# Graph attention with residual and layer norm, by leading adjacency entries

A Trainium2 kernel in Tile, and a series of changes to it. Each change is traced through the code, then its result is given.

`leading_rows` treats every softmax row as one-hot, which holds when its largest adjacency entry leads by more than the scores can make up. Over 32 steps the SP queue streams adjacency blocks of 128 rows; VectorE takes segment maxima and their positions, GpSimd gathers the leading segment and then the x row, and TensorE turns that row, multiplies it by the head-averaged W and, for most blocks, adds x in PSUM, before ScalarE, VectorE and GpSimd normalise into `hold`. `hold` carries W in blocks 16 to 31 until x is loaded over it. `test` compares each row's lead with `lead_by`, a bound made of the largest row norm and the head vectors, and blocks with a failing row are computed again by the full softmax in `general`. Tile places the semaphores from the order of accesses in the code, and pool slots limit how far the stages run ahead.

## The reference

~~~python
import numpy as np
import jax
import jax.numpy as jnp
def _softmax(x, axis=-1):
    return jax.nn.softmax(x, axis=axis)
def _gelu(x):
    return jax.nn.gelu(x, approximate=True)
def _silu(x):
    return jax.nn.silu(x)
def _sigmoid(x):
    return jax.nn.sigmoid(x)
def _layernorm(x, axis=-1, eps=1e-5):
    m = jnp.mean(x, axis=axis, keepdims=True)
    v = jnp.var(x, axis=axis, keepdims=True)
    return (x - m) / jnp.sqrt(v + eps)
def _scatter_add(tgt, idx, src, axis=0):
    return tgt.at[idx].add(src)
def _segment_sum(src, seg, n):
    return jax.ops.segment_sum(src, seg, n)
kernel_name = 'mk_adj_resnorm_d1_adj_512_30ed13'
def setup_inputs(seed: int = 0):
    np.random.seed(seed)
    _w = jnp.asarray
    def _rec_inputs():
        import jax
        import jax.numpy as jnp
        _gk = jax.random.key(seed)
        x = -0.0002928 + 1 * jax.random.normal(jax.random.fold_in(_gk, 1), (4096, 512), jnp.float32)
        _w = (1.0 + jnp.arange(4096, dtype=jnp.float32)) ** -0.5
        _w = _w / _w.mean()
        _pij = jnp.clip(0.00390625 * _w[:, None] * _w[None, :], 0.0, 1.0)
        _a = jax.random.uniform(jax.random.fold_in(_gk, 2), (4096, 4096)) < _pij
        _a = jnp.logical_or(_a, jnp.eye(4096, dtype=bool))
        _af = _a.astype(jnp.float32)
        _af = _af * jax.random.uniform(jax.random.fold_in(_gk, 3), (4096, 4096), jnp.float32, 0.05, 1e+09)
        adj = _af
        return x, adj
    x, adj = _rec_inputs()
    def _L0_gnn_setup():
        import jax, jax.numpy as jnp
        import numpy as np
        N_HEADS = 4
        N_HIDDEN = 512
        SLOPE = 0.01
        NEG = -1000000000.0
        key = jax.random.key(seed)
        k1, k2, k3, k4 = jax.random.split(key, 4)
        N, F_IN = (8192, 512)
        h = jax.random.normal(k1, (N, F_IN), dtype=jnp.float32)
        W = jax.random.normal(k2, (F_IN, N_HIDDEN * N_HEADS), dtype=jnp.float32) * 0.05
        a = jax.random.normal(k3, (N_HEADS, 2 * N_HIDDEN, 1), dtype=jnp.float32) * 0.05
        adj_mat = jnp.where(jax.random.uniform(k4, (N, N)) < 0.01, 0.0, NEG).astype(jnp.float32)
        return {'h': h, 'adj_mat': adj_mat, 'W': W, 'a': a}
    _L0_gnn_all = _L0_gnn_setup()
    _L0_gnn_in = {k: v for k, v in _L0_gnn_all.items() if k in ('W', 'a', )}
    del _L0_gnn_all
    return {
        "x": x,
        "adj": adj,
        "L0_gnn_W": _L0_gnn_in["W"],
        "L0_gnn_a": _L0_gnn_in["a"],
    }
def reference(x, adj, L0_gnn_W, L0_gnn_a):
    import jax
    import jax.numpy as jnp
    def _L0_gnn_ref(h, adj_mat, W, a):
        import jax, jax.numpy as jnp
        import numpy as np
        N_HEADS = 4
        N_HIDDEN = 512
        SLOPE = 0.01
        NEG = -1000000000.0
        N = h.shape[0]
        ht = (h @ W).reshape(N, N_HEADS, N_HIDDEN).transpose(1, 0, 2)
        a_src = a[:, :N_HIDDEN, 0]
        a_dst = a[:, N_HIDDEN:, 0]
        src = jnp.einsum('hnd,hd->hn', ht, a_src)
        dst = jnp.einsum('hnd,hd->hn', ht, a_dst)
        e = jax.nn.leaky_relu(src[:, :, None] + dst[:, None, :], SLOPE) + adj_mat[None]
        att = jax.nn.softmax(e, axis=-1)
        h_prime = jnp.einsum('hij,hjd->hid', att, ht)
        return h_prime.mean(axis=0)
    x = _layernorm(x + _L0_gnn_ref(x, adj, L0_gnn_W, L0_gnn_a), axis=-1)
    return x
~~~

## The kernel

This version passes the check below.

~~~python
from contextlib import ExitStack
import concourse.bass as bass
import concourse.tile as tile
from concourse import mybir
from concourse.bass import ds, ts
from concourse.masks import make_identity
from concourse._compat import with_exitstack
F32 = mybir.dt.float32
U32 = mybir.dt.uint32
I32 = mybir.dt.int32
AF = mybir.ActivationFunctionType
OP = mybir.AluOpType
AX = mybir.AxisListType
SLOPE = 0.01
EPS = 1e-5
LOWEST = -3.4028234663852886e38
HINTED = tuple(getattr(mybir.EngineType, name) for name in ("PE", "Activation", "DVE", "Pool"))
P = 128
C = 512
E = 32
E_EARLY = 16
EARLY = 18
@with_exitstack
def gat_resnorm_kernel(
    ctx: ExitStack,
    tc: tile.TileContext,
    x: bass.AP,
    adj: bass.AP,
    W: bass.AP,
    a: bass.AP,
    out: bass.AP,
):
    nc = tc.nc
    N, D = x.shape
    H = a.shape[0]
    KB = D // P
    NB = N // P
    ctx.enter_context(tc.manual_schedule())
    keep = ctx.enter_context(tc.tile_pool(name="keep", bufs=1))
    ident = keep.tile([P, P], F32, name="ident")
    v = keep.tile([P, KB, 2 * H], F32, name="v")
    n_bad = keep.tile([1, NB], I32, name="n_bad")
    any_bad = keep.tile([1, 1], I32, name="any_bad")
    leading_rows(tc, x, adj, W, a, out, ident, v, n_bad, any_bad)
    flag = nc.values_load(any_bad[0:1, 0:1], min_val=0, max_val=N)
    with tc.If(flag > 0, preferred_fallthrough_block=True, label="general"):
        general(tc, x, adj, W, out, ident, v, n_bad)
@with_exitstack
def leading_rows(ctx, tc, x, adj, W, a, out, ident, v, n_bad, any_bad):
    nc = tc.nc
    N, D = x.shape
    H = a.shape[0]
    KB, NB, S = D // P, N // P, N // E
    S_EARLY = N // E_EARLY
    AHEAD = 5
    Q = 4
    PIECES = 4
    LATE = NB - Q
    BEHIND = LATE - Q
    once = ctx.enter_context(tc.tile_pool(name="once", bufs=1))
    adj_pool = ctx.enter_context(tc.tile_pool(name="adj_pool", bufs=AHEAD + 1))
    y_pool = ctx.enter_context(tc.tile_pool(name="y_pool", bufs=4))
    lead_pool = ctx.enter_context(tc.tile_pool(name="lead_pool", bufs=2 * Q + 1))
    small = ctx.enter_context(tc.tile_pool(name="small", bufs=5))
    rows = ctx.enter_context(tc.tile_pool(name="rows", bufs=2))
    psum = ctx.enter_context(tc.tile_pool(name="psum", bufs=4, space=bass.MemoryType.PSUM))
    adj_rows = adj.rearrange("(p nb) m -> nb p m", nb=NB)
    adj_segs = adj.rearrange("n (s e) -> (n s) e", e=E)
    adj_segs_early = adj.rearrange("n (s e) -> (n s) e", e=E_EARLY)
    x_rows = x.rearrange("(p nb) d -> p nb d", nb=NB)
    out_rows = out.rearrange("(p nb) d -> p nb d", nb=NB)
    w_blocks = W.rearrange("(p kb) (h d) -> p (kb h) d", p=P, h=H)
    once.tile([P, 24], F32, name="pad")
    hold = once.tile([P, NB, D], F32, name="hold")
    w_at = NB - KB * H
    w_sum = once.tile([P, KB, D], F32, name="w_sum")
    a_rows = once.tile([2 * H, D], F32, name="a_rows")
    once.tile([P, 32], F32, name="pad_end")
    adj_t = {}
    def pieces(ib):
        return PIECES if ib == NB - 1 else 2 if ib >= LATE else 1
    def load_adj(ib):
        if 0 <= ib < NB:
            t = adj_t[ib] = adj_pool.tile([P, N], F32, name="adj_t")
            n = pieces(ib)
            for k in range(n):
                nc.sync.dma_start(t[:, ts(k, N // n)], adj_rows[ib][:, ts(k, N // n)])
    def load_x(lo, n):
        nc.sync.dma_start(hold[:, ds(lo, n), :], x_rows[:, ds(lo, n), :])
    def load_w(kb, n):
        nc.sync.dma_start(hold[:, ds(w_at + kb * H, n * H), :], w_blocks[:, ds(kb * H, n * H), :])
    load_adj(0)
    for s in range(2):
        for h in range(0, H, H // 2):
            nc.scalar.dma_start(
                a_rows[ds(s * H + h, H // 2), :], a[ds(h, H // 2), ts(s, D), :].rearrange("h d o -> h (d o)")
            )
    for kb in range(0, KB, 2):
        load_w(kb, 2)
        load_adj(kb // 2 + 1)
    for ib in range(KB // 2 + 1, AHEAD):
        load_adj(ib)
    load_x(0, Q)
    make_identity(nc, ident)
    first = once.tile([P, NB], U32, name="first")
    nc.gpsimd.iota(first[:, :EARLY], pattern=[[S_EARLY, EARLY]], base=0, channel_multiplier=NB * S_EARLY)
    nc.gpsimd.iota(first[:, EARLY:], pattern=[[S, NB - EARLY]], base=EARLY * S, channel_multiplier=NB * S)
    ones = once.tile([P, P], F32, name="ones")
    nc.gpsimd.memset(ones, 1.0)
    width = once.tile([P, 2], U32, name="width")
    nc.gpsimd.iota(width, pattern=[[E_EARLY - E, 2]], base=E, channel_multiplier=0)
    power = once.tile([P, 3], F32, name="power")
    nc.gpsimd.memset(power, -0.5)
    eps = once.tile([P, 1], F32, name="eps")
    nc.gpsimd.memset(eps, EPS)
    top = once.tile([P, NB, 8], F32, name="top")
    inner = once.tile([P, NB, 8], F32, name="inner")
    xx = once.tile([P, NB], F32, name="xx")
    nm = once.tile([P, NB], F32, name="nm")
    sd = once.tile([P, NB], F32, name="sd")
    lead_by = once.tile([P, 1], F32, name="lead_by")
    seg_of, at_of, lead_of, y_t, yt_of, o_ps = {}, {}, {}, {}, {}, {}
    def segment_maxima(ib, lo, hi):
        e = E_EARLY if ib < EARLY else E
        if lo == 0:
            seg_of[ib] = small.tile([P, N // e], F32, name=f"seg{e}", bufs=2)
        n = max(pieces(ib), 2)
        for k in range(lo * n // PIECES, hi * n // PIECES):
            nc.vector.tensor_reduce(
                seg_of[ib][:, ts(k, N // e // n)],
                adj_t[ib][:, ts(k, N // n)].rearrange("p (s e) -> p s e", e=e), axis=AX.X, op=OP.max,
            )
    def find_segment(ib):
        seg = seg_of.pop(ib)
        nc.vector.max(out=top[:, ib, :], in_=seg)
        at = at_of[ib] = small.tile([P, 8], U32, name="at")
        nc.vector.max_index(at, top[:, ib, :], seg)
        if ib < NB - 1:
            fetch_segment(ib)
    def fetch_segment(ib):
        at = at_of.pop(ib)
        row = small.tile([P, 1], U32, name="row")
        nc.gpsimd.tensor_tensor(row, at[:, 0:1], first[:, ib : ib + 1], op=OP.add)
        early = ib < EARLY
        if early:
            lead = lead_pool.tile([P, E_EARLY], F32, name="lead_early", bufs=8)
        else:
            lead = lead_pool.tile([P, E], F32, name="lead")
        nc.gpsimd.indirect_dma_start(
            out=lead, out_offset=None, in_=adj_segs_early if early else adj_segs,
            in_offset=bass.IndirectOffsetOnAxis(ap=row[:, :1], axis=0),
        )
        lead_of[ib] = lead
        if ib < NB - 1:
            start = at_of[ib] = small.tile([P, 1], U32, name="start")
            nc.gpsimd.tensor_tensor(start, at[:, 0:1], width[:, int(early) : int(early) + 1], op=OP.mult)
    def gather_rows(ib, col):
        y = y_t[ib] = y_pool.tile([P, D], F32, name="y")
        nc.gpsimd.indirect_dma_start(
            out=y, out_offset=None, in_=x,
            in_offset=bass.IndirectOffsetOnAxis(ap=col[:, :1], axis=0),
        )
    def find_inner(ib):
        nc.vector.max(out=inner[:, ib, :], in_=lead_of[ib])
    def find_column(ib):
        if ib < BEHIND:
            find_inner(ib)
        within = small.tile([P, 8], U32, name="within")
        nc.vector.max_index(within, top[:, ib, :], lead_of[ib])
        col = small.tile([P, 1], U32, name="col")
        nc.gpsimd.tensor_tensor(col, at_of.pop(ib), within[:, 0:1], op=OP.add)
        gather_rows(ib, col)
    def find_column_in_row(ib):
        col = small.tile([P, 8], U32, name="col")
        nc.vector.max_index(col, top[:, ib, :], adj_t[ib])
        gather_rows(ib, col)
    def turn(ib):
        y = y_t.pop(ib)
        tp = psum.tile([P, KB, P], F32, name="tp", bufs=2)
        for kb in range(KB):
            nc.tensor.transpose(tp[:, kb, :], y[:, ds(kb, P, KB)], ident)
        yt = yt_of[ib] = rows.tile([P, KB, P], F32, name="yt")
        nc.scalar.copy(yt, tp)
    def residual(ib):
        start = ib not in o_ps
        if start:
            o_ps[ib] = psum.tile([P, D], F32, name="o")
        nc.tensor.matmul(o_ps[ib], ident, hold[:, ib, :], start=start, stop=False)
    def products(ib, lo=0, hi=KB):
        start = ib not in o_ps
        if start:
            o_ps[ib] = psum.tile([P, D], F32, name="o")
        for kb in range(lo, hi):
            nc.tensor.matmul(
                o_ps[ib], yt_of[ib][:, kb, :], w_sum[:, kb, :],
                start=(start and kb == 0), stop=(kb == KB - 1),
            )
    def row_norm(ib):
        sq = rows.tile([P, D], F32, name="sq")
        nc.scalar.activation(sq, hold[:, ib, :], AF.Square, accum_out=xx[:, ib : ib + 1])
    def put_by(ib):
        if ib == BEHIND:
            o_ps["by"] = adj_pool.tile([P, N // D, D], F32, name="adj_t")
        nc.scalar.copy(o_ps["by"][:, ib - BEHIND, :], o_ps.pop(ib))
    def add_x(engine, ib):
        o = o_ps[ib] = o_ps["by"][:, ib - BEHIND, :]
        engine.tensor_add(o, o, hold[:, ib, :])
    def stats(ib):
        o, i = o_ps[ib], slice(ib, ib + 1)
        sq = rows.tile([P, D], F32, name="sq")
        nc.scalar.activation(sq, o, AF.Identity, scale=-1.0 / D, accum_out=nm[:, i])
        sq = rows.tile([P, D], F32, name="sq")
        nc.scalar.activation(sq, o, AF.Square, bias=nm[:, i], accum_out=sd[:, i])
    def rstd(i):
        nc.gpsimd.tensor_scalar(sd[:, i], sd[:, i], 1.0 / D, EPS, op0=OP.mult, op1=OP.add)
        nc.gpsimd.tensor_tensor(sd[:, i], sd[:, i], power[:, : i.stop - i.start], op=OP.pow)
        nc.gpsimd.tensor_mul(nm[:, i], nm[:, i], sd[:, i])
    def finish(ib):
        i = slice(ib, ib + 1)
        nc.scalar.activation(hold[:, ib, :], o_ps.pop(ib), AF.Identity, bias=nm[:, i], scale=sd[:, i])
    def residual_in_halves(ib):
        o_ps[ib] = [psum.tile([P, D // 2], F32, name="o") for _ in range(2)]
        for k, o in enumerate(o_ps[ib]):
            nc.tensor.matmul(o, ident, hold[:, ib, ts(k, D // 2)], start=True, stop=False)
    def products_of_half(ib, k):
        for kb in range(KB):
            nc.tensor.matmul(
                o_ps[ib][k], yt_of[ib][:, kb, :], w_sum[:, kb, ts(k, D // 2)],
                start=False, stop=(kb == KB - 1),
            )
    mean_var, rt = {}, {}
    def moments(ib):
        if ib < NB - 1:
            st = small.tile([P, nc.vector.BN_STATS_DIM], F32, name="st", bufs=2)
            nc.vector.bn_stats(st, o_ps[ib])
        else:
            st = halves_st
        mv = mean_var[ib] = small.tile([P, nc.vector.BN_AGGR_DIM], F32, name="mv", bufs=3)
        nc.vector.bn_aggr(mv, st)
        r = rt[ib] = sd[:, ib : ib + 1]
        nc.scalar.activation(r, mv[:, 1:2], AF.Sqrt, bias=eps)
    def factor(ib, shift=False):
        nc.vector.reciprocal(rt[ib], rt[ib])
        if shift:
            nc.vector.scalar_tensor_tensor(
                nm[:, ib : ib + 1], mean_var[ib][:, 0:1], -1.0, rt[ib], op0=OP.mult, op1=OP.mult
            )
    def normalise(ib, o, columns=slice(0, D)):
        nc.vector.tensor_scalar(
            hold[:, ib, columns], o, mean_var[ib][:, 0:1], rt[ib], op0=OP.subtract, op1=OP.mult
        )
    halves_st = once.tile([P, 2, nc.vector.BN_STATS_DIM], F32, name="halves_st")
    def stats_of_half(ib, k):
        nc.vector.bn_stats(halves_st[:, k, :], o_ps[ib][k])
    def finish_in_halves(ib):
        halves, i = o_ps.pop(ib), slice(ib, ib + 1)
        normalise(ib, halves[0], slice(0, D // 2))
        nc.scalar.activation(hold[:, ib, D // 2 :], halves[1], AF.Identity, bias=nm[:, i], scale=sd[:, i])
    def store(queue, lo, n):
        queue.dma_start(out_rows[:, ds(lo, n), :], hold[:, ds(lo, n), :])
    def mean_of_heads(kb):
        o = psum.tile([P, D], F32, name="o")
        for h in range(H):
            nc.tensor.matmul(o, ident, hold[:, w_at + kb * H + h, :], start=(h == 0), stop=(h == H - 1))
        nc.scalar.activation(w_sum[:, kb, :], o, AF.Copy, scale=1.0 / H)
    at_d = once.tile([P, KB, 2 * H], F32, name="at_d")
    vn = once.tile([P, 1], F32, name="vn")
    pv = psum.tile([P, KB, 2 * H], F32, name="pv", bufs=1)
    def turn_a():
        tp = psum.tile([P, KB, P], F32, name="tp", bufs=2)
        for k in range(KB):
            nc.tensor.transpose(tp[:, k, : 2 * H], a_rows[:, ts(k, P)], ident[: 2 * H, : 2 * H])
        nc.scalar.copy(at_d, tp[:, :, : 2 * H])
    def turn_w(kb, h):
        tp = psum.tile([P, KB, P], F32, name="tp", bufs=2)
        for k in range(KB):
            nc.tensor.transpose(tp[:, k, :], hold[:, w_at + kb * H + h, ts(k, P)], ident)
        wt = rows.tile([P, KB, P], F32, name="wt")
        nc.scalar.copy(wt, tp)
        return wt
    def head_vector(kb, h, wt):
        for k in range(KB):
            nc.tensor.matmul(
                pv[:, kb, h : 2 * H : H], wt[:, k, :], at_d[:, k, h : 2 * H : H],
                start=(k == 0), stop=(k == KB - 1),
            )
    def head_norms():
        nc.vector.tensor_copy(v, pv)
        vv = once.tile([P, KB, 2 * H], F32, name="vv")
        nc.vector.tensor_mul(vv, v, v)
        pn = psum.tile([P, KB, 2 * H], F32, name="px", bufs=1)
        nc.tensor.matmul(pn, ones, vv, start=True, stop=True)
        n2 = once.tile([P, 2 * H], F32, name="n2")
        nc.vector.tensor_reduce(n2, pn.rearrange("p k c -> p c k"), axis=AX.X, op=OP.add)
        nc.scalar.activation(n2, n2, AF.Sqrt)
        both = once.tile([P, H], F32, name="both")
        nc.vector.tensor_add(both, n2[:, :H], n2[:, H:])
        nc.vector.tensor_reduce(vn, both, axis=AX.X, op=OP.max)
    xg = once.tile([1, 1], F32, name="xg")
    of_bound = {}
    def bound(part):
        if part == 0:
            xm = once.tile([P, 1], F32, name="xm")
            nc.vector.tensor_reduce(xm, xx, axis=AX.X, op=OP.max)
            px = of_bound[0] = psum.tile([1, P], F32, name="px", bufs=1)
            nc.tensor.transpose(px, xm, ident)
        elif part == 1:
            nc.vector.tensor_reduce(xg, of_bound[0], axis=AX.X, op=OP.max)
        elif part == 2:
            pb = of_bound[2] = psum.tile([P, 1], F32, name="px", bufs=1)
            nc.tensor.matmul(pb, ones[0:1, :], xg, start=True, stop=True)
        else:
            nc.vector.tensor_mul(lead_by, of_bound[2], vn)
            nc.vector.tensor_scalar(lead_by, lead_by, 1.05, 110.0, op0=OP.mult, op1=OP.add)
    gap = once.tile([P, NB], F32, name="gap")
    def test():
        a1 = top[:, :, 0]
        nc.vector.tensor_tensor(gap, top[:, :, 1], inner[:, :, 1], op=OP.max)
        size = once.tile([P, NB], F32, name="size")
        nc.vector.scalar_tensor_tensor(size, a1, -1.0, a1, op0=OP.mult, op1=OP.max)
        nc.vector.tensor_sub(gap, a1, gap)
        nc.vector.tensor_scalar(size, size, -(2.0 ** -22), lead_by, op0=OP.mult, op1=OP.subtract)
        nc.vector.scalar_tensor_tensor(gap, gap, 0.9999, size, op0=OP.mult, op1=OP.add)
        nc.vector.tensor_scalar(gap, gap, 0.0, None, op0=OP.is_gt)
    def count():
        pg = psum.tile([1, NB], F32, name="px", bufs=1)
        nc.tensor.matmul(pg, ones[:, 0:1], gap, start=True, stop=True)
        return pg
    def report(pg):
        nc.vector.tensor_scalar(n_bad, pg, -1.0, float(P), op0=OP.mult, op1=OP.add)
        total = once.tile([1, 1], F32, name="total")
        nc.vector.tensor_reduce(total, pg, axis=AX.X, op=OP.add)
        nc.vector.tensor_scalar(any_bad, total, -1.0, float(N), op0=OP.mult, op1=OP.add)
    x_at = {Q - 1: (Q, 2 * Q), 3 * Q - 1: (3 * Q, Q), 4 * Q - 1: (4 * Q, 2 * Q)}
    vectors = [(kb, h) for kb in range(KB) for h in range(H)]
    vectors_at = {t: 2 if t < 3 else 1 for t in range(1, 15)}
    COLUMN, PROJECT, STATS, FINISH = 2, 3, 4, 6
    for t in range(NB):
        if t == NB // 2:
            tc.mark_branch_hint_location("general", engines=HINTED)
        if t in x_at:
            load_x(*x_at[t])
        if t + AHEAD == NB - 1:
            load_x(LATE, Q)
        load_adj(t + AHEAD)
        middle = 1 if t == NB - 1 else 2
        segment_maxima(t, 0, middle)
        if t >= COLUMN:
            find_column(t - COLUMN)
        segment_maxima(t, middle, PIECES)
        pair = FINISH <= t < BEHIND + FINISH and t % 2 == 0
        if pair:
            rstd(slice(t - FINISH, t - FINISH + 2))
        if t == NB - 1:
            for ib in (BEHIND, BEHIND + 2):
                load_x(ib, 2)
        find_segment(t)
        if t < 2:
            mean_of_heads(t)
        elif t == 2:
            mean_of_heads(2)
            mean_of_heads(3)
        if t == 0:
            turn_a()
        turned = [(*vectors[0], turn_w(*vectors.pop(0))) for _ in range(vectors_at.get(t, 0))]
        if t == 16:
            head_norms()
        ib = t - PROJECT
        if t == NB - 1:
            for late in range(LATE, NB):
                row_norm(late)
        if t == NB - 2:
            residual(LATE)
            residual(LATE + 1)
        if ib >= 0:
            turn(ib)
            if ib > BEHIND:
                products(ib - 1, KB - 1, KB)
            if ib < BEHIND:
                residual(ib)
        for some in turned:
            head_vector(*some)
        if ib >= 0:
            products(ib, 0, KB if ib < BEHIND else KB - 1)
        if t >= BEHIND + STATS:
            put_by(t - STATS)
        elif t >= STATS:
            stats(t - STATS)
            row_norm(t - STATS)
        if pair:
            finish(t - FINISH)
            finish(t - FINISH + 1)
    for ib in range(BEHIND, LATE):
        row_norm(ib)
    nc.scalar.activation(xx, xx, AF.Sqrt)
    for ib in range(0, 2 * Q, Q):
        store(nc.sync, ib, Q)
    for ib in range(2 * Q, 4 * Q, 2):
        store(nc.sync, ib, 2)
    for ib in range(4 * Q, BEHIND, Q):
        store(nc.sync, ib, Q)
    add_x(nc.gpsimd, BEHIND)
    find_column(NB - 2)
    fetch_segment(NB - 1)
    add_x(nc.gpsimd, BEHIND + 1)
    find_column_in_row(NB - 1)
    add_x(nc.gpsimd, BEHIND + 2)
    products(LATE, KB - 1, KB)
    turn(NB - 3)
    residual_in_halves(NB - 1)
    products(NB - 3, 0, 1)
    stats(BEHIND)
    bound(0)
    moments(LATE)
    bound(1)
    products(NB - 3, 1, KB - 1)
    bound(2)
    stats(BEHIND + 1)
    factor(LATE)
    normalise(LATE, o_ps.pop(LATE))
    for ib in range(BEHIND, NB):
        find_inner(ib)
    bound(3)
    test()
    turn(NB - 2)
    stats(BEHIND + 2)
    rstd(slice(BEHIND, BEHIND + 3))
    products(NB - 3, KB - 1, KB)
    pg = count()
    products(NB - 2, 0, KB - 1)
    report(pg)
    moments(NB - 3)
    factor(NB - 3)
    normalise(NB - 3, o_ps.pop(NB - 3))
    turn(NB - 1)
    products(NB - 2, KB - 1, KB)
    add_x(nc.vector, LATE - 1)
    finish(BEHIND)
    finish(BEHIND + 1)
    moments(LATE - 1)
    finish(BEHIND + 2)
    products_of_half(NB - 1, 0)
    products_of_half(NB - 1, 1)
    nc.vector.tensor_add(hold[:, NB - 2, :], o_ps[NB - 2], hold[:, NB - 2, :])
    o_ps[NB - 2] = hold[:, NB - 2, :]
    moments(NB - 2)
    factor(LATE - 1, shift=True)
    finish(LATE - 1)
    stats_of_half(NB - 1, 0)
    factor(NB - 2)
    normalise(NB - 2, o_ps.pop(NB - 2))
    stats_of_half(NB - 1, 1)
    moments(NB - 1)
    factor(NB - 1, shift=True)
    finish_in_halves(NB - 1)
    for ib, n in ((LATE, 2), (BEHIND, 2), (BEHIND + 2, 2), (NB - 2, 1)):
        store(nc.sync, ib, n)
    store(nc.sync, NB - 1, 1)
@with_exitstack
def general(ctx, tc, x, adj, W, out, ident, v, n_bad):
    nc = tc.nc
    N, D = x.shape
    KB, NB, NCH, Q = D // P, N // P, N // C, C // P
    H = v.shape[2] // 2
    const = ctx.enter_context(tc.tile_pool(name="const", bufs=1))
    x_sb = const.tile([P, NB, D], F32, name="x_sb")
    dst_b = const.tile([P, H, N], F32, name="dst_b")
    src = const.tile([P, NB, H], F32, name="src")
    w_sb = const.tile([P, KB, H * D], F32, name="w_sb")
    x_blocks = x.rearrange("(nb p) d -> p nb d", p=P)
    w_blocks = W.rearrange("(kb p) m -> p kb m", p=P)
    with ExitStack() as pre:
        sd_all = pre.enter_context(tc.tile_pool(name="all", bufs=1)).tile([2 * H, N], F32, name="sd_all")
        two = pre.enter_context(tc.tile_pool(name="two", bufs=2))
        pps = pre.enter_context(tc.tile_pool(name="pps", bufs=2, space=bass.MemoryType.PSUM))
        for g in range(NCH):
            nc.gpsimd.dma_start(x_sb[:, ts(g, Q), :], x_blocks[:, ts(g, Q), :])
        for kb in range(KB):
            nc.gpsimd.dma_start(w_sb[:, kb, :], w_blocks[:, kb, :])
        for g in range(NCH):
            xT = two.tile([P, KB, C], F32, name="xT")
            for q in range(Q):
                ps = pps.tile([P, KB, P], F32, name="ps_x")
                for kb in range(KB):
                    nc.tensor.transpose(ps[:, kb, :], x_sb[:, g * Q + q, ds(kb, P, KB)], ident)
                nc.scalar.copy(xT[:, :, ts(q, P)], ps)
            ps = pps.tile([2 * H, C], F32, name="ps_sd")
            for kb in range(KB):
                nc.tensor.matmul(ps, v[:, kb, :], xT[:, kb, :], start=(kb == 0), stop=(kb == KB - 1))
            sd = sd_all[:, ts(g, C)]
            nc.vector.tensor_copy(sd, ps)
            for h in range(H):
                pb = pps.tile([P, C], F32, name="ps_b")
                one_hot = ident[: 2 * H, H + h : H + h + 1].to_broadcast([2 * H, P])
                nc.tensor.matmul(pb, one_hot, sd, start=True, stop=True)
                nc.vector.tensor_copy(dst_b[:, h, ts(g, C)], pb)
        for g in range(NCH):
            pt = pps.tile([P, Q, 2 * H], F32, name="ps_s")
            for q in range(Q):
                rows_of = sd_all[:, ds(g * Q + q, P, NB)]
                nc.tensor.transpose(pt[:, q, :], rows_of, ident[: 2 * H, : 2 * H])
            nc.vector.tensor_copy(src[:, ts(g, Q), :], pt[:, :, :H])
    score = ctx.enter_context(tc.tile_pool(name="score", bufs=1))
    turned = ctx.enter_context(tc.tile_pool(name="turned", bufs=2))
    stat = ctx.enter_context(tc.tile_pool(name="stat", bufs=2))
    psum = ctx.enter_context(tc.tile_pool(name="psum_g", bufs=2, space=bass.MemoryType.PSUM))
    def block(ib):
        src_i = stat.tile([P, H], F32, name="src_i", bufs=1)
        nc.vector.tensor_copy(src_i, src[:, ds(ib, 1), :].rearrange("p o h -> p (o h)"))
        held = psum.tile([P, D], F32, name="o_ps", bufs=1)
        adj_t = score.tile([P, N], F32, name="adj_g")
        nc.gpsimd.dma_start(adj_t, adj[ds(ib, P, NB), :])
        for h in range(H):
            s = score.tile([P, N], F32, name="s")
            nc.scalar.activation(s, dst_b[:, h, :], AF.Identity, bias=src_i[:, h : h + 1])
            nc.vector.scalar_tensor_tensor(s, s, SLOPE, s, op0=OP.mult, op1=OP.max)
            m = stat.tile([P, 1], F32, name="m")
            nc.vector.tensor_tensor_reduce(
                out=s, in0=s, in1=adj_t, scale=1.0, scalar=LOWEST, op0=OP.add, op1=OP.max, accum_out=m
            )
            nc.vector.tensor_scalar_mul(m, m, -1.0)
            z = stat.tile([P, 1], F32, name="z")
            nc.scalar.activation(s, s, AF.Exp, bias=m, accum_out=z)
            y_ps = psum.tile([P, D], F32, name="y_ps")
            for c in range(NCH):
                ps = psum.tile([P, Q, P], F32, name="pt_ps")
                for q in range(Q):
                    nc.tensor.transpose(ps[:, q, :], s[:, ds(c * C + q * P, P)], ident)
                pt = turned.tile([P, Q, P], F32, name="pt")
                (nc.scalar.copy if c % 2 else nc.vector.tensor_copy)(pt, ps)
                for q in range(Q):
                    nc.tensor.matmul(
                        y_ps, pt[:, q, :], x_sb[:, c * Q + q, :],
                        start=(c == 0 and q == 0), stop=(c == NCH - 1 and q == Q - 1),
                    )
            nc.vector.tensor_scalar_mul(z, z, float(H))
            nc.vector.reciprocal(z, z)
            y = turned.tile([P, D], F32, name="y_g")
            nc.vector.tensor_scalar_mul(y, y_ps, z)
            ps = psum.tile([P, Q, P], F32, name="pt_ps")
            for q in range(Q):
                nc.tensor.transpose(ps[:, q, :], y[:, ts(q, P)], ident)
            yt = turned.tile([P, KB, P], F32, name="pt")
            nc.scalar.copy(yt, ps)
            for kb in range(KB):
                nc.tensor.matmul(
                    held, yt[:, kb, :], w_sb[:, kb, ts(h, D)],
                    start=(h == 0 and kb == 0), stop=(h == H - 1 and kb == KB - 1),
                )
        r = turned.tile([P, D], F32, name="y_g")
        nc.gpsimd.dma_start(r, x[ds(ib, P, NB), :])
        nc.vector.tensor_add(r, r, held)
        st = stat.tile([P, nc.vector.BN_STATS_DIM], F32, name="st_g")
        nc.vector.bn_stats(st, r)
        mv = stat.tile([P, nc.vector.BN_AGGR_DIM], F32, name="mv_g")
        nc.vector.bn_aggr(mv, st)
        sd = stat.tile([P, 1], F32, name="sd_g")
        nc.vector.tensor_scalar_add(sd, mv[:, 1:2], EPS)
        nc.scalar.activation(sd, sd, AF.Sqrt)
        nc.vector.reciprocal(sd, sd)
        nc.vector.tensor_scalar(r, r, mv[:, 0:1], sd, op0=OP.subtract, op1=OP.mult)
        nc.gpsimd.dma_start(out[ds(ib, P, NB), :], r)
    with tc.For_i(0, NB, 1) as ib:
        of_block = stat.tile([1, 1], I32, name="of_block", bufs=1)
        nc.vector.tensor_copy(of_block, n_bad[0:1, ds(ib, 1)])
        here = nc.values_load(of_block[0:1, 0:1], min_val=0, max_val=P)
        with tc.If(here > 0):
            block(ib)
_INS = ['x', 'adj', 'L0_gnn_W', 'L0_gnn_a']
_OUTS = [((4096, 512), 'float32')]
def kernel(**inputs):
    import numpy as _np
    import concourse.bacc as _bacc
    import concourse.tile as _tile
    from concourse import mybir as _mybir
    from concourse.bass_utils import run_bass_kernel_spmd as _run
    nc = _bacc.Bacc("TRN2", target_bir_lowering=False, num_devices=1)
    arrays, args = {}, []
    for name in _INS:
        a = _np.ascontiguousarray(inputs[name])
        arrays[f"in_{name}_dram"] = a
        args.append(nc.dram_tensor(f"in_{name}_dram", a.shape, _mybir.dt.from_np(a.dtype), kind="ExternalInput").ap())
    for i, (shape, dtype) in enumerate(_OUTS):
        dt = _mybir.dt.from_np(_np.dtype(dtype))
        args.append(nc.dram_tensor(f"out_{i}_dram", shape, dt, kind="ExternalOutput").ap())
    with _tile.TileContext(nc) as tc:
        gat_resnorm_kernel(tc, *args)
    r = _run(nc, [arrays], core_ids=[0])
    got = tuple(r.results[0][f"out_{i}_dram"] for i in range(len(_OUTS)))
    return got[0]
~~~

## The check

Each version is built for the chip and then run in the instruction-level simulator with its race detector on. The run must end, and the outputs must be finite and agree with the reference within bounds. A version can fail by a data race (a PSUM bank conflict among them), a semaphore race, a deadlock, NaN or inf, wrong values, a read of memory that it has not written, or a refusal by the build. The simulator fills memory that was never written with NaN and refuses most reads of bytes that still belong to an earlier tile. Tile gives a tile its slot at its first write; tiles of one tag take their slots in the order in which the code first writes them, while other ready work may be reordered; a deadlock over slots is found when the kernel is built.

## Change 1, to the kernel above

~~~diff
--- before.py
+++ after.py
@@ -331,7 +331,7 @@
         total = once.tile([1, 1], F32, name="total")
         nc.vector.tensor_reduce(total, pg, axis=AX.X, op=OP.add)
         nc.vector.tensor_scalar(any_bad, total, -1.0, float(N), op0=OP.mult, op1=OP.add)
-    x_at = {Q - 1: (Q, 2 * Q), 3 * Q - 1: (3 * Q, Q), 4 * Q - 1: (4 * Q, 2 * Q)}
+    x_at = {lo - 1: (lo, Q) for lo in range(Q, BEHIND, Q)}
     vectors = [(kb, h) for kb in range(KB) for h in range(H)]
     vectors_at = {t: 2 if t < 3 else 1 for t in range(1, 15)}
     COLUMN, PROJECT, STATS, FINISH = 2, 3, 4, 6
@@ -340,8 +340,6 @@
             tc.mark_branch_hint_location("general", engines=HINTED)
         if t in x_at:
             load_x(*x_at[t])
-        if t + AHEAD == NB - 1:
-            load_x(LATE, Q)
         load_adj(t + AHEAD)
         middle = 1 if t == NB - 1 else 2
         segment_maxima(t, 0, middle)
@@ -352,8 +350,8 @@
         if pair:
             rstd(slice(t - FINISH, t - FINISH + 2))
         if t == NB - 1:
-            for ib in (BEHIND, BEHIND + 2):
-                load_x(ib, 2)
+            for ib, n in ((BEHIND, 2), (LATE, Q), (BEHIND + 2, 2)):
+                load_x(ib, n)
         find_segment(t)
         if t < 2:
             mean_of_heads(t)
~~~

The change loads x into hold in five groups of Q blocks during the loop and moves the load of the blocks from LATE on to the last step. Two things are to be checked: whether turn_w and mean_of_heads have read every W row of hold before load_x overwrites it, and whether hold contains x for LATE and LATE + 1 when residual reads them at t == NB - 2.

`w_at = NB - KB * H` is 16, so the W rows of (kb, h) lie in `hold` block 16 + 4·kb + h. `mean_of_heads` reads all sixteen blocks at t = 0, 1 and 2. `vectors_at` issues two `turn_w` calls at t = 1 and at t = 2 and one at each of t = 3 to 14. `x_at` now loads blocks 4, 8, 12, 16 and 20 onward at t = 3, 7, 11, 15 and 19. The first W block is overwritten at t = 15, after its last read, and `residual(ib)` follows at t = ib + 3. This place holds.

At t = 30 `residual(LATE)` and `residual(LATE + 1)` multiply `ident` by `hold` blocks 28 and 29. The only load of x into them now stands at t = 31. Until then they contain W for kb = 3, h = 0 and 1, and Tile makes the later load wait for these reads.

Both PSUM groups therefore open with W entries of size 0.05 in place of x of size 1. `products` adds the projection, no later line adds x, and `normalise` writes rows 32p + 28 and 32p + 29 without their residual.

Verdict: it gives wrong values.

Result: the version gave wrong values.

~~~text
output 0 (4096, 512): relative error 2.529e-01 (under 2e-2 is asked for); farthest at (2781, 253): -0.8600776195526123 for 3.396172046661377
~~~

## Change 2, to the kernel above

~~~diff
--- before.py
+++ after.py
@@ -203,8 +203,8 @@
             o_ps["by"] = adj_pool.tile([P, N // D, D], F32, name="adj_t")
         nc.scalar.copy(o_ps["by"][:, ib - BEHIND, :], o_ps.pop(ib))
     def add_x(engine, ib):
-        o = o_ps[ib] = o_ps["by"][:, ib - BEHIND, :]
-        engine.tensor_add(o, o, hold[:, ib, :])
+        engine.tensor_add(hold[:, ib, :], hold[:, ib, :], o_ps["by"][:, ib - BEHIND, :])
+        o_ps[ib] = hold[:, ib, :]
     def stats(ib):
         o, i = o_ps[ib], slice(ib, ib + 1)
         sq = rows.tile([P, D], F32, name="sq")
@@ -306,6 +306,7 @@
             nc.tensor.transpose(px, xm, ident)
         elif part == 1:
             nc.vector.tensor_reduce(xg, of_bound[0], axis=AX.X, op=OP.max)
+            nc.scalar.activation(xg, xg, AF.Sqrt)
         elif part == 2:
             pb = of_bound[2] = psum.tile([P, 1], F32, name="px", bufs=1)
             nc.tensor.matmul(pb, ones[0:1, :], xg, start=True, stop=True)
~~~

The change makes add_x accumulate into hold instead of the put-by buffer and adds a square root of xg inside bound. Two things are to be checked: whether lead_by still bounds the score spread, given the square root already taken of xx, and whether row_norm reads x from hold[:, BEHIND] through hold[:, LATE - 1] before add_x overwrites those blocks.

After the loop `nc.scalar.activation(xx, xx, AF.Sqrt)` turns sums of squares into norms, so `xg` is already the largest norm, and the added line takes the root of that norm. The Cauchy-Schwarz bound is lost for general inputs. For these inputs a row of x has 512 unit normals, so the largest norm is about 25 and its root 5. W and a have entries of 0.05, so each head vector has norm about 1.28 and `vn` is about 2.6. `lead_by` is about 5 · 2.6 · 1.05 + 110 = 124, while the scores spread over at most 1.01 · 25 · 2.6 = 66. A row that passes `test` keeps a lead of at least 58, and weights of e^-58 vanish.

`load_x` brings blocks 24 to 27 at t = 31. `for ib in range(BEHIND, LATE):` calls `row_norm` on them directly after the loop, ahead of `add_x(nc.gpsimd, BEHIND)`, so Tile makes each overwrite wait for that read. `residual` in the loop is called only for `ib < BEHIND` and for blocks 28 and 29. `stats`, `moments` and the elementwise in-place `finish` then read the sum from `hold`, as they need.

Verdict: it passes the check.

Result: the version passed the check.

## Change 3, to the kernel above

~~~diff
--- before.py
+++ after.py
@@ -19,7 +19,9 @@
 C = 512
 E = 32
 E_EARLY = 16
+E_LAST = 64
 EARLY = 18
+LAST = 4
 @with_exitstack
 def gat_resnorm_kernel(
     ctx: ExitStack,
@@ -50,8 +52,7 @@
     nc = tc.nc
     N, D = x.shape
     H = a.shape[0]
-    KB, NB, S = D // P, N // P, N // E
-    S_EARLY = N // E_EARLY
+    KB, NB = D // P, N // P
     AHEAD = 5
     Q = 4
     PIECES = 4
@@ -60,13 +61,14 @@
     once = ctx.enter_context(tc.tile_pool(name="once", bufs=1))
     adj_pool = ctx.enter_context(tc.tile_pool(name="adj_pool", bufs=AHEAD + 1))
     y_pool = ctx.enter_context(tc.tile_pool(name="y_pool", bufs=4))
-    lead_pool = ctx.enter_context(tc.tile_pool(name="lead_pool", bufs=2 * Q + 1))
+    lead_pool = ctx.enter_context(tc.tile_pool(name="lead_pool", bufs=1))
+    LEADS = (8, 8, LAST)
     small = ctx.enter_context(tc.tile_pool(name="small", bufs=5))
     rows = ctx.enter_context(tc.tile_pool(name="rows", bufs=2))
     psum = ctx.enter_context(tc.tile_pool(name="psum", bufs=4, space=bass.MemoryType.PSUM))
     adj_rows = adj.rearrange("(p nb) m -> nb p m", nb=NB)
-    adj_segs = adj.rearrange("n (s e) -> (n s) e", e=E)
-    adj_segs_early = adj.rearrange("n (s e) -> (n s) e", e=E_EARLY)
+    spans = ((E_EARLY, 0, EARLY), (E, EARLY, NB - LAST), (E_LAST, NB - LAST, NB))
+    adj_segs = {e: adj.rearrange("n (s e) -> (n s) e", e=e) for e, _, _ in spans}
     x_rows = x.rearrange("(p nb) d -> p nb d", nb=NB)
     out_rows = out.rearrange("(p nb) d -> p nb d", nb=NB)
     w_blocks = W.rearrange("(p kb) (h d) -> p (kb h) d", p=P, h=H)
@@ -103,12 +105,15 @@
     load_x(0, Q)
     make_identity(nc, ident)
     first = once.tile([P, NB], U32, name="first")
-    nc.gpsimd.iota(first[:, :EARLY], pattern=[[S_EARLY, EARLY]], base=0, channel_multiplier=NB * S_EARLY)
-    nc.gpsimd.iota(first[:, EARLY:], pattern=[[S, NB - EARLY]], base=EARLY * S, channel_multiplier=NB * S)
+    for e, lo, hi in spans:
+        nc.gpsimd.iota(
+            first[:, lo:hi], pattern=[[N // e, hi - lo]], base=lo * N // e, channel_multiplier=NB * N // e
+        )
     ones = once.tile([P, P], F32, name="ones")
     nc.gpsimd.memset(ones, 1.0)
-    width = once.tile([P, 2], U32, name="width")
-    nc.gpsimd.iota(width, pattern=[[E_EARLY - E, 2]], base=E, channel_multiplier=0)
+    width = once.tile([P, len(spans)], U32, name="width")
+    for k, (e, _, _) in enumerate(spans):
+        nc.gpsimd.iota(width[:, k : k + 1], pattern=[[0, 1]], base=e, channel_multiplier=0)
     power = once.tile([P, 3], F32, name="power")
     nc.gpsimd.memset(power, -0.5)
     eps = once.tile([P, 1], F32, name="eps")
@@ -119,9 +124,11 @@
     nm = once.tile([P, NB], F32, name="nm")
     sd = once.tile([P, NB], F32, name="sd")
     lead_by = once.tile([P, 1], F32, name="lead_by")
+    def span_of(ib):
+        return next(k for k, (_, lo, hi) in enumerate(spans) if lo <= ib < hi)
     seg_of, at_of, lead_of, y_t, yt_of, o_ps = {}, {}, {}, {}, {}, {}
     def segment_maxima(ib, lo, hi):
-        e = E_EARLY if ib < EARLY else E
+        e = spans[span_of(ib)][0]
         if lo == 0:
             seg_of[ib] = small.tile([P, N // e], F32, name=f"seg{e}", bufs=2)
         n = max(pieces(ib), 2)
@@ -141,19 +148,17 @@
         at = at_of.pop(ib)
         row = small.tile([P, 1], U32, name="row")
         nc.gpsimd.tensor_tensor(row, at[:, 0:1], first[:, ib : ib + 1], op=OP.add)
-        early = ib < EARLY
-        if early:
-            lead = lead_pool.tile([P, E_EARLY], F32, name="lead_early", bufs=8)
-        else:
-            lead = lead_pool.tile([P, E], F32, name="lead")
+        k = span_of(ib)
+        e = spans[k][0]
+        lead = lead_pool.tile([P, e], F32, name=f"lead{e}", bufs=LEADS[k])
         nc.gpsimd.indirect_dma_start(
-            out=lead, out_offset=None, in_=adj_segs_early if early else adj_segs,
+            out=lead, out_offset=None, in_=adj_segs[e],
             in_offset=bass.IndirectOffsetOnAxis(ap=row[:, :1], axis=0),
         )
         lead_of[ib] = lead
         if ib < NB - 1:
             start = at_of[ib] = small.tile([P, 1], U32, name="start")
-            nc.gpsimd.tensor_tensor(start, at[:, 0:1], width[:, int(early) : int(early) + 1], op=OP.mult)
+            nc.gpsimd.tensor_tensor(start, at[:, 0:1], width[:, k : k + 1], op=OP.mult)
     def gather_rows(ib, col):
         y = y_t[ib] = y_pool.tile([P, D], F32, name="y")
         nc.gpsimd.indirect_dma_start(
@@ -405,47 +410,50 @@
     add_x(nc.gpsimd, BEHIND + 1)
     find_column_in_row(NB - 1)
     add_x(nc.gpsimd, BEHIND + 2)
+    residual(LATE)
     products(LATE, KB - 1, KB)
+    residual_in_halves(NB - 1)
     turn(NB - 3)
-    residual_in_halves(NB - 1)
-    products(NB - 3, 0, 1)
+    residual(NB - 3)
+    products(NB - 3, 0, KB - 1)
+    row_norm(NB - 2)
+    row_norm(NB - 1)
+    moments(LATE)
+    for ib in range(BEHIND, NB):
+        find_inner(ib)
+    bound(0)
+    products(NB - 3, KB - 1, KB)
     stats(BEHIND)
-    bound(0)
-    moments(LATE)
-    bound(1)
-    products(NB - 3, 1, KB - 1)
-    bound(2)
-    stats(BEHIND + 1)
     factor(LATE)
     normalise(LATE, o_ps.pop(LATE))
-    for ib in range(BEHIND, NB):
-        find_inner(ib)
+    bound(1)
+    turn(NB - 2)
+    bound(2)
+    add_x(nc.vector, LATE - 1)
+    stats(BEHIND + 1)
+    moments(LATE - 1)
+    products(NB - 2, 0, 2)
     bound(3)
     test()
-    turn(NB - 2)
+    pg = count()
+    products(NB - 2, 2, KB - 1)
     stats(BEHIND + 2)
-    rstd(slice(BEHIND, BEHIND + 3))
-    products(NB - 3, KB - 1, KB)
-    pg = count()
-    products(NB - 2, 0, KB - 1)
+    rstd(slice(BEHIND, BEHIND + 2))
+    rstd(slice(BEHIND + 2, BEHIND + 3))
+    moments(NB - 3)
     report(pg)
-    moments(NB - 3)
+    turn(NB - 1)
+    factor(LATE - 1, shift=True)
     factor(NB - 3)
     normalise(NB - 3, o_ps.pop(NB - 3))
-    turn(NB - 1)
-    products(NB - 2, KB - 1, KB)
-    add_x(nc.vector, LATE - 1)
     finish(BEHIND)
     finish(BEHIND + 1)
-    moments(LATE - 1)
-    finish(BEHIND + 2)
+    products(NB - 2, KB - 1, KB)
     products_of_half(NB - 1, 0)
     products_of_half(NB - 1, 1)
     nc.vector.tensor_add(hold[:, NB - 2, :], o_ps[NB - 2], hold[:, NB - 2, :])
     o_ps[NB - 2] = hold[:, NB - 2, :]
     moments(NB - 2)
-    factor(LATE - 1, shift=True)
-    finish(LATE - 1)
     stats_of_half(NB - 1, 0)
     factor(NB - 2)
     normalise(NB - 2, o_ps.pop(NB - 2))
~~~

The change gives the last four blocks 64-wide segments with their own lead tiles and reorders the work after the loop. Two things are to be checked: whether residual adds x exactly once to o_ps[LATE] and o_ps[NB - 3], counting the calls at t == NB - 2, and whether hold[:, BEHIND + 2] and hold[:, LATE - 1] receive their normalised rows before store.

At t = 30 the loop still runs `residual(LATE)` and `residual(LATE + 1)`, which open the PSUM groups of blocks 28 and 29 with x. After the loop `residual(LATE)` and `residual(NB - 3)` run again, and NB - 3 is 29. Both blocks are already in `o_ps`, so `start` is False. By the Trainium skill's page "PSUM — Partial Sum Buffer", a matmul without the first flag adds where the written bit is set. Both groups hold 2x plus the projection when `moments` reads them, so the normalised rows are wrong.

`load_x` put x into `hold` blocks 26 and 27 at t = 31. Their sums with the projection are formed in `o_ps["by"]`, and only `finish` carries them into `hold`. The new tail calls `finish(BEHIND)` and `finish(BEHIND + 1)`; the calls for `BEHIND + 2` and `LATE - 1` are deleted. The statistics of both blocks are computed and never applied, and the store of `(BEHIND + 2, 2)` writes bare x.

The doubled residual comes first in execution, but neither fault stops the run. Blocks 26 and 27 depart further, since their projection is missing altogether.

Verdict: it gives wrong values.

Result: the version gave wrong values.

~~~text
output 0 (4096, 512): relative error 1.409e-01 (under 2e-2 is asked for); farthest at (250, 82): -1.0139656066894531 for 1.3470957279205322
~~~

## Change 4, to the kernel above

~~~diff
--- before.py
+++ after.py
@@ -19,7 +19,9 @@
 C = 512
 E = 32
 E_EARLY = 16
+E_LAST = 64
 EARLY = 18
+LAST = 4
 @with_exitstack
 def gat_resnorm_kernel(
     ctx: ExitStack,
@@ -50,8 +52,7 @@
     nc = tc.nc
     N, D = x.shape
     H = a.shape[0]
-    KB, NB, S = D // P, N // P, N // E
-    S_EARLY = N // E_EARLY
+    KB, NB = D // P, N // P
     AHEAD = 5
     Q = 4
     PIECES = 4
@@ -60,13 +61,14 @@
     once = ctx.enter_context(tc.tile_pool(name="once", bufs=1))
     adj_pool = ctx.enter_context(tc.tile_pool(name="adj_pool", bufs=AHEAD + 1))
     y_pool = ctx.enter_context(tc.tile_pool(name="y_pool", bufs=4))
-    lead_pool = ctx.enter_context(tc.tile_pool(name="lead_pool", bufs=2 * Q + 1))
+    lead_pool = ctx.enter_context(tc.tile_pool(name="lead_pool", bufs=1))
+    LEADS = (8, 8, LAST)
     small = ctx.enter_context(tc.tile_pool(name="small", bufs=5))
     rows = ctx.enter_context(tc.tile_pool(name="rows", bufs=2))
     psum = ctx.enter_context(tc.tile_pool(name="psum", bufs=4, space=bass.MemoryType.PSUM))
     adj_rows = adj.rearrange("(p nb) m -> nb p m", nb=NB)
-    adj_segs = adj.rearrange("n (s e) -> (n s) e", e=E)
-    adj_segs_early = adj.rearrange("n (s e) -> (n s) e", e=E_EARLY)
+    spans = ((E_EARLY, 0, EARLY), (E, EARLY, NB - LAST), (E_LAST, NB - LAST, NB))
+    adj_segs = {e: adj.rearrange("n (s e) -> (n s) e", e=e) for e, _, _ in spans}
     x_rows = x.rearrange("(p nb) d -> p nb d", nb=NB)
     out_rows = out.rearrange("(p nb) d -> p nb d", nb=NB)
     w_blocks = W.rearrange("(p kb) (h d) -> p (kb h) d", p=P, h=H)
@@ -103,12 +105,15 @@
     load_x(0, Q)
     make_identity(nc, ident)
     first = once.tile([P, NB], U32, name="first")
-    nc.gpsimd.iota(first[:, :EARLY], pattern=[[S_EARLY, EARLY]], base=0, channel_multiplier=NB * S_EARLY)
-    nc.gpsimd.iota(first[:, EARLY:], pattern=[[S, NB - EARLY]], base=EARLY * S, channel_multiplier=NB * S)
+    for e, lo, hi in spans:
+        nc.gpsimd.iota(
+            first[:, lo:hi], pattern=[[N // e, hi - lo]], base=lo * N // e, channel_multiplier=NB * N // e
+        )
     ones = once.tile([P, P], F32, name="ones")
     nc.gpsimd.memset(ones, 1.0)
-    width = once.tile([P, 2], U32, name="width")
-    nc.gpsimd.iota(width, pattern=[[E_EARLY - E, 2]], base=E, channel_multiplier=0)
+    width = once.tile([P, len(spans)], U32, name="width")
+    for k, (e, _, _) in enumerate(spans):
+        nc.gpsimd.iota(width[:, k : k + 1], pattern=[[0, 1]], base=e, channel_multiplier=0)
     power = once.tile([P, 3], F32, name="power")
     nc.gpsimd.memset(power, -0.5)
     eps = once.tile([P, 1], F32, name="eps")
@@ -119,9 +124,11 @@
     nm = once.tile([P, NB], F32, name="nm")
     sd = once.tile([P, NB], F32, name="sd")
     lead_by = once.tile([P, 1], F32, name="lead_by")
+    def span_of(ib):
+        return next(k for k, (_, lo, hi) in enumerate(spans) if lo <= ib < hi)
     seg_of, at_of, lead_of, y_t, yt_of, o_ps = {}, {}, {}, {}, {}, {}
     def segment_maxima(ib, lo, hi):
-        e = E_EARLY if ib < EARLY else E
+        e = spans[span_of(ib)][0]
         if lo == 0:
             seg_of[ib] = small.tile([P, N // e], F32, name=f"seg{e}", bufs=2)
         n = max(pieces(ib), 2)
@@ -141,19 +148,17 @@
         at = at_of.pop(ib)
         row = small.tile([P, 1], U32, name="row")
         nc.gpsimd.tensor_tensor(row, at[:, 0:1], first[:, ib : ib + 1], op=OP.add)
-        early = ib < EARLY
-        if early:
-            lead = lead_pool.tile([P, E_EARLY], F32, name="lead_early", bufs=8)
-        else:
-            lead = lead_pool.tile([P, E], F32, name="lead")
+        k = span_of(ib)
+        e = spans[k][0]
+        lead = lead_pool.tile([P, e], F32, name=f"lead{e}", bufs=LEADS[k])
         nc.gpsimd.indirect_dma_start(
-            out=lead, out_offset=None, in_=adj_segs_early if early else adj_segs,
+            out=lead, out_offset=None, in_=adj_segs[e],
             in_offset=bass.IndirectOffsetOnAxis(ap=row[:, :1], axis=0),
         )
         lead_of[ib] = lead
         if ib < NB - 1:
             start = at_of[ib] = small.tile([P, 1], U32, name="start")
-            nc.gpsimd.tensor_tensor(start, at[:, 0:1], width[:, int(early) : int(early) + 1], op=OP.mult)
+            nc.gpsimd.tensor_tensor(start, at[:, 0:1], width[:, k : k + 1], op=OP.mult)
     def gather_rows(ib, col):
         y = y_t[ib] = y_pool.tile([P, D], F32, name="y")
         nc.gpsimd.indirect_dma_start(
~~~

The change gives the last four blocks 64-wide segments and replaces the early/late choice with a table, spans, that selects segment width, offsets and lead tiles. Two things are to be checked: whether first and width give each span the right segment row and starting column, and whether the slots in LEADS suffice for the lead tiles kept until find_inner runs after the loop.

Row 32p + ib of `adj` has N // e segments, so its segment rows start at (32p + ib) · N // e. Each `iota` has step N // e, base lo · N // e and channel multiplier 32 · N // e. For e = 64 that is 64, 28 · 64 = 1792 and 2048; for e = 32 it is 128, 2304 and 4096. `width` column k holds 16, 32 or 64, so `start` is segment times width, the column at which `within` counts. `segment_maxima` fits too: two pieces of 2048 columns give 32 maxima each, and the four pieces of block 31 give 16 each.

`lead16` serves blocks 0 to 17 from 8 slots, each tile read for the last time by `find_column` two steps after its gather. `lead32` serves ten blocks, 18 to 27. Block 26 takes the slot of block 18, read at t = 20, and block 27 that of block 19, read at t = 21. Blocks 24 to 27 then stay in four of the eight slots until `find_inner` after the loop. `lead64` has four slots for blocks 28 to 31, so none of those tiles waits.

Verdict: it passes the check.

Result: the version passed the check.

## Change 5, on top of change 4

~~~diff
--- before.py
+++ after.py
@@ -58,8 +58,9 @@
     PIECES = 4
     LATE = NB - Q
     BEHIND = LATE - Q
+    SLOTS = AHEAD + 1
+    PAIRED = range(4, 18)
     once = ctx.enter_context(tc.tile_pool(name="once", bufs=1))
-    adj_pool = ctx.enter_context(tc.tile_pool(name="adj_pool", bufs=AHEAD + 1))
     y_pool = ctx.enter_context(tc.tile_pool(name="y_pool", bufs=4))
     lead_pool = ctx.enter_context(tc.tile_pool(name="lead_pool", bufs=1))
     LEADS = (8, 8, LAST)
@@ -68,11 +69,13 @@
     psum = ctx.enter_context(tc.tile_pool(name="psum", bufs=4, space=bass.MemoryType.PSUM))
     adj_rows = adj.rearrange("(p nb) m -> nb p m", nb=NB)
     spans = ((E_EARLY, 0, EARLY), (E, EARLY, NB - LAST), (E_LAST, NB - LAST, NB))
+    adj_pairs = adj.rearrange("(p nb) m -> p nb m", nb=NB)
     adj_segs = {e: adj.rearrange("n (s e) -> (n s) e", e=e) for e, _, _ in spans}
     x_rows = x.rearrange("(p nb) d -> p nb d", nb=NB)
     out_rows = out.rearrange("(p nb) d -> p nb d", nb=NB)
     w_blocks = W.rearrange("(p kb) (h d) -> p (kb h) d", p=P, h=H)
     once.tile([P, 24], F32, name="pad")
+    ring = once.tile([P, SLOTS, N], F32, name="adj_t")
     hold = once.tile([P, NB, D], F32, name="hold")
     w_at = NB - KB * H
     w_sum = once.tile([P, KB, D], F32, name="w_sum")
@@ -81,9 +84,14 @@
     adj_t = {}
     def pieces(ib):
         return PIECES if ib == NB - 1 else 2 if ib >= LATE else 1
+    def load_pair(ib):
+        slot = ib % SLOTS
+        for k in range(2):
+            adj_t[ib + k] = ring[:, slot + k, :]
+        nc.sync.dma_start(ring[:, ds(slot, 2), :], adj_pairs[:, ds(ib, 2), :])
     def load_adj(ib):
         if 0 <= ib < NB:
-            t = adj_t[ib] = adj_pool.tile([P, N], F32, name="adj_t")
+            t = adj_t[ib] = ring[:, ib % SLOTS, :]
             n = pieces(ib)
             for k in range(n):
                 nc.sync.dma_start(t[:, ts(k, N // n)], adj_rows[ib][:, ts(k, N // n)])
@@ -92,16 +100,14 @@
     def load_w(kb, n):
         nc.sync.dma_start(hold[:, ds(w_at + kb * H, n * H), :], w_blocks[:, ds(kb * H, n * H), :])
     load_adj(0)
-    for s in range(2):
-        for h in range(0, H, H // 2):
-            nc.scalar.dma_start(
-                a_rows[ds(s * H + h, H // 2), :], a[ds(h, H // 2), ts(s, D), :].rearrange("h d o -> h (d o)")
-            )
+    for s, h, n in ((0, 0, H), (1, 0, H // 2), (1, H // 2, H // 2)):
+        nc.scalar.dma_start(a_rows[ds(s * H + h, n), :], a[ds(h, n), ts(s, D), :].rearrange("h d o -> h (d o)"))
     for kb in range(0, KB, 2):
         load_w(kb, 2)
         load_adj(kb // 2 + 1)
-    for ib in range(KB // 2 + 1, AHEAD):
+    for ib in range(KB // 2 + 1, PAIRED[0]):
         load_adj(ib)
+    load_pair(PAIRED[0])
     load_x(0, Q)
     make_identity(nc, ident)
     first = once.tile([P, NB], U32, name="first")
@@ -205,7 +211,7 @@
         nc.scalar.activation(sq, hold[:, ib, :], AF.Square, accum_out=xx[:, ib : ib + 1])
     def put_by(ib):
         if ib == BEHIND:
-            o_ps["by"] = adj_pool.tile([P, N // D, D], F32, name="adj_t")
+            o_ps["by"] = ring[:, (ib + 2) % SLOTS, :].rearrange("p (b d) -> p b d", d=D)
         nc.scalar.copy(o_ps["by"][:, ib - BEHIND, :], o_ps.pop(ib))
     def add_x(engine, ib):
         o = o_ps[ib] = o_ps["by"][:, ib - BEHIND, :]
@@ -340,22 +346,33 @@
     vectors = [(kb, h) for kb in range(KB) for h in range(H)]
     vectors_at = {t: 2 if t < 3 else 1 for t in range(1, 15)}
     COLUMN, PROJECT, STATS, FINISH = 2, 3, 4, 6
+    SLACK = range(5, PAIRED[-1] + 4)
     for t in range(NB):
+        steps = [t - 1] if t in SLACK else [t]
+        if t == SLACK[0]:
+            steps = []
+        elif t == SLACK[-1] + 1:
+            steps = [t - 1, t]
         if t == NB // 2:
             tc.mark_branch_hint_location("general", engines=HINTED)
         if t in x_at:
             load_x(*x_at[t])
         if t + AHEAD == NB - 1:
             load_x(LATE, Q)
-        load_adj(t + AHEAD)
+        if t + AHEAD in PAIRED[2:]:
+            if t % 2 == 0:
+                load_pair(t + AHEAD - 1)
+        else:
+            load_adj(t + AHEAD)
         middle = 1 if t == NB - 1 else 2
         segment_maxima(t, 0, middle)
-        if t >= COLUMN:
-            find_column(t - COLUMN)
+        for u in steps:
+            if u >= COLUMN:
+                find_column(u - COLUMN)
         segment_maxima(t, middle, PIECES)
-        pair = FINISH <= t < BEHIND + FINISH and t % 2 == 0
-        if pair:
-            rstd(slice(t - FINISH, t - FINISH + 2))
+        pairs = [u - FINISH for u in steps if FINISH <= u < BEHIND + FINISH and u % 2 == 0]
+        for ib in pairs:
+            rstd(slice(ib, ib + 2))
         if t == NB - 1:
             for ib in (BEHIND, BEHIND + 2):
                 load_x(ib, 2)
@@ -370,31 +387,35 @@
         turned = [(*vectors[0], turn_w(*vectors.pop(0))) for _ in range(vectors_at.get(t, 0))]
         if t == 16:
             head_norms()
-        ib = t - PROJECT
         if t == NB - 1:
             for late in range(LATE, NB):
                 row_norm(late)
         if t == NB - 2:
             residual(LATE)
             residual(LATE + 1)
-        if ib >= 0:
-            turn(ib)
-            if ib > BEHIND:
-                products(ib - 1, KB - 1, KB)
-            if ib < BEHIND:
-                residual(ib)
+        for u in steps:
+            ib = u - PROJECT
+            if ib >= 0:
+                turn(ib)
+                if ib > BEHIND:
+                    products(ib - 1, KB - 1, KB)
+                if ib < BEHIND:
+                    residual(ib)
+            for some in turned:
+                head_vector(*some)
+            turned = []
+            if ib >= 0:
+                products(ib, 0, KB if ib < BEHIND else KB - 1)
+            if u >= BEHIND + STATS:
+                put_by(u - STATS)
+            elif u >= STATS:
+                stats(u - STATS)
+                row_norm(u - STATS)
         for some in turned:
             head_vector(*some)
-        if ib >= 0:
-            products(ib, 0, KB if ib < BEHIND else KB - 1)
-        if t >= BEHIND + STATS:
-            put_by(t - STATS)
-        elif t >= STATS:
-            stats(t - STATS)
-            row_norm(t - STATS)
-        if pair:
-            finish(t - FINISH)
-            finish(t - FINISH + 1)
+        for ib in pairs:
+            finish(ib)
+            finish(ib + 1)
     for ib in range(BEHIND, LATE):
         row_norm(ib)
     nc.scalar.activation(xx, xx, AF.Sqrt)
~~~

The change replaces adj_pool with one tile, ring, loads blocks 4 to 17 in pairs, and runs the later stages one step behind until a double step. Two things are to be checked: whether load_pair, load_adj and put_by write a ring slot only after its previous block's last read, and whether the double step gets its "o" slots before the finish calls that follow it.

Block b occupies ring slot b % 6 and is read by `segment_maxima` at t = b. `load_pair(ib)` runs at t = ib - 4 for ib = 6 to 16, and the previous blocks, ib - 6 and ib - 5, are read by t = ib - 5. From t = 13 `load_adj` writes block t + 5 over block t - 1, read one step earlier. At t = 0 it loads block 5 a second time, with the same rows, five steps ahead of the reader. `put_by` starts at step 28 in slot 26 % 6 = 2, whose block 26 was read at t = 26, and no block 32 follows.

`SLACK` is 5 to 20, so t = 21 runs steps 20 and 21. Blocks 14, 15 and 16 hold "o" slots, `residual(17)` takes the fourth, and `residual(18)` waits for block 14. `finish(14)` needs `rstd` over 14 and 15, whose `stats` ran at t = 19 and t = 20. The ScalarE work ahead of it needs the turns of 17 and 18 and the products up to 17, all ahead of `residual(18)` on TensorE. Hence `finish(14)` runs while `residual(18)` waits, and frees its slot.

Verdict: it passes the check.

Result: the version passed the check.

## Change 6, on top of change 5

~~~diff
--- before.py
+++ after.py
@@ -59,7 +59,7 @@
     LATE = NB - Q
     BEHIND = LATE - Q
     SLOTS = AHEAD + 1
-    PAIRED = range(4, 18)
+    PAIRED = range(4, 16)
     once = ctx.enter_context(tc.tile_pool(name="once", bufs=1))
     y_pool = ctx.enter_context(tc.tile_pool(name="y_pool", bufs=4))
     lead_pool = ctx.enter_context(tc.tile_pool(name="lead_pool", bufs=1))
@@ -100,8 +100,11 @@
     def load_w(kb, n):
         nc.sync.dma_start(hold[:, ds(w_at + kb * H, n * H), :], w_blocks[:, ds(kb * H, n * H), :])
     load_adj(0)
-    for s, h, n in ((0, 0, H), (1, 0, H // 2), (1, H // 2, H // 2)):
-        nc.scalar.dma_start(a_rows[ds(s * H + h, n), :], a[ds(h, n), ts(s, D), :].rearrange("h d o -> h (d o)"))
+    for s in range(2):
+        for h in range(0, H, H // 2):
+            nc.scalar.dma_start(
+                a_rows[ds(s * H + h, H // 2), :], a[ds(h, H // 2), ts(s, D), :].rearrange("h d o -> h (d o)")
+            )
     for kb in range(0, KB, 2):
         load_w(kb, 2)
         load_adj(kb // 2 + 1)
@@ -419,11 +422,7 @@
     for ib in range(BEHIND, LATE):
         row_norm(ib)
     nc.scalar.activation(xx, xx, AF.Sqrt)
-    for ib in range(0, 2 * Q, Q):
-        store(nc.sync, ib, Q)
-    for ib in range(2 * Q, 4 * Q, 2):
-        store(nc.sync, ib, 2)
-    for ib in range(4 * Q, BEHIND, Q):
+    for ib in range(0, BEHIND, Q):
         store(nc.sync, ib, Q)
     add_x(nc.gpsimd, BEHIND)
     find_column(NB - 2)
~~~

The change ends paired loading at block 15, splits the first a_rows load in two again, and stores all blocks before BEHIND in groups of Q. Two things are to be checked: whether the load_pair to load_adj handover loads each block once into a ring slot already read, and whether the double step, now at t == 19, finds its rstd inputs written and its "o" slots obtainable.

`PAIRED[2:]` is now 6 to 15, so pairs are loaded at t = 2, 4, 6, 8 and 10. The last, `load_pair(14)`, writes slots 2 and 3, whose blocks 8 and 9 were read at t = 8 and 9. At t = 11 the else branch takes over with `load_adj(16)` in slot 4, whose block 10 was read at t = 10, and each later block follows one step behind its slot's last reader. No block is skipped at the handover. Block 5 alone is loaded twice, by `load_pair(4)` and at t = 0, with the same rows and ahead of its read at t = 5.

`SLACK` is 5 to 18, and t = 19 runs steps 18 and 19 with `pairs` equal to [12]. `rstd` reads columns 12 and 13, and `stats(13)` belongs to step 17, run at t = 18, so both are written. Blocks 12 to 15 fill the four "o" slots and `residual(16)` waits for block 12. `finish(12)` reads only block 12's sums and column 12 of `nm` and `sd`, and ScalarE's earlier work needs nothing after `residual(16)`, so the slot comes free. The six stores cover blocks 0 to 23, the last of them finished at step 28.

Verdict: it passes the check.

Result: the version passed the check.

## Change 7, on top of change 5

~~~diff
--- before.py
+++ after.py
@@ -74,8 +74,8 @@
     x_rows = x.rearrange("(p nb) d -> p nb d", nb=NB)
     out_rows = out.rearrange("(p nb) d -> p nb d", nb=NB)
     w_blocks = W.rearrange("(p kb) (h d) -> p (kb h) d", p=P, h=H)
+    ring = once.tile([P, SLOTS, N], F32, name="adj_t")
     once.tile([P, 24], F32, name="pad")
-    ring = once.tile([P, SLOTS, N], F32, name="adj_t")
     hold = once.tile([P, NB, D], F32, name="hold")
     w_at = NB - KB * H
     w_sum = once.tile([P, KB, D], F32, name="w_sum")
@@ -346,7 +346,7 @@
     vectors = [(kb, h) for kb in range(KB) for h in range(H)]
     vectors_at = {t: 2 if t < 3 else 1 for t in range(1, 15)}
     COLUMN, PROJECT, STATS, FINISH = 2, 3, 4, 6
-    SLACK = range(5, PAIRED[-1] + 4)
+    SLACK = range(5, PAIRED[-1] + 3)
     for t in range(NB):
         steps = [t - 1] if t in SLACK else [t]
         if t == SLACK[0]:
~~~

The change allocates ring ahead of pad and shortens SLACK by one, so the double step comes at t == 20. Two things are to be checked: whether the four "o" slots cover the two blocks projected in the double step, and whether stats has written nm and sd for both blocks of a pair before rstd reads them in that step.

`SLACK` is now 5 to 19, so t = 20 runs steps 19 and 20. `finish(12)` and `finish(13)` belong to step 18, which ran at t = 19, so blocks 14 and 15 hold two "o" slots on entry. `residual(16)` takes the third and `residual(17)` the fourth. Four slots cover the double step. Placing `ring` ahead of `pad` changes only addresses.

`pairs` is computed from both steps: step 20 is even, so it contains 14. `rstd(slice(ib, ib + 2))` therefore stands in front of the loop that runs the stages, and it reads `sd` columns 14 and 15. `stats(u - STATS)` writes column 14 at step 18, in t = 19. It writes column 15 at step 19, which lies in this same t = 20, further down in the code.

`sd` is a `once` tile without a memset, and nothing has written its column 15 so far. The first instruction of `rstd`, `nc.gpsimd.tensor_scalar(sd[:, i], sd[:, i], 1.0 / D, EPS, op0=OP.mult, op1=OP.add)`, reads column 15 unwritten. A chip would be harmed as well, since `stats(15)` then leaves a raw sum of squares as the scale for `finish(15)`.

Verdict: it reads memory that it has not written, or goes out of bounds.

Result: the version read memory that it had not written, or went out of bounds.

~~~text
RuntimeError: Attempt to read data for sbuf tensor sd_121 (id: 23) accessed memory that's partially uninitialized
~~~
